# A change to a kernel

A Trainium2 kernel in raw Bass. Each change is traced through the code before it is run; then its result is given, and at the end why.

## The inputs

From the reference program:

~~~python
kernel_name = 'mk_prb_d1_jaxref_r8_c9dc63'
_drawn_inputs = setup_inputs
def setup_inputs(seed: int=0):
    np.random.seed(seed)
    _w = jnp.asarray
    def _L0_attn_setup():
        import jax, jax.numpy as jnp
        import numpy as np
        HEADS = 16
        SCALE = 8.0
        EPS = 1e-12
        def _l2norm(t):
            n = jnp.sqrt(jnp.sum(t * t, axis=-1, keepdims=True))
            return t / jnp.maximum(n, EPS)
        key = jax.random.key(seed)
        k0, k1, k2, k3, k4 = jax.random.split(key, 5)
        b, n, d = (1, 512, 128)
        w_scale = 1.0 / np.sqrt(d)
        return {'x': jax.random.normal(k0, (b, n, d), dtype=jnp.float32), 'Wq': jax.random.normal(k1, (d, d), dtype=jnp.float32) * w_scale, 'Wk': jax.random.normal(k2, (d, d), dtype=jnp.float32) * w_scale, 'Wv': jax.random.normal(k3, (d, d), dtype=jnp.float32) * w_scale, 'Wo': jax.random.normal(k4, (d, d), dtype=jnp.float32) * w_scale}
    _L0_attn_in = _L0_attn_setup()
    def _L0_ffn_setup():
        import jax, jax.numpy as jnp
        import numpy as np
        B, S, H, M, E, K = (4, 256, 128, 512, 8, 2)
        key = jax.random.key(seed)
        ks = jax.random.split(key, 6)
        x = jax.random.normal(ks[0], (B, S, H), dtype=jnp.float32)
        Wr = jax.random.normal(ks[1], (E, H), dtype=jnp.float32) * (1.0 / np.sqrt(H))
        W1 = jax.random.normal(ks[2], (E, M, H), dtype=jnp.float32) * np.sqrt(2.0 / (H + M))
        b1 = jax.random.normal(ks[3], (E, M), dtype=jnp.float32) * 1e-06
        W2 = jax.random.normal(ks[4], (E, H, M), dtype=jnp.float32) * np.sqrt(2.0 / (H + M))
        b2 = jax.random.normal(ks[5], (E, H), dtype=jnp.float32) * 1e-06
        return {'x': x, 'Wr': Wr, 'W1': W1, 'b1': b1, 'W2': W2, 'b2': b2}
    _L0_ffn_in = _L0_ffn_setup()
    _d = {'L0_attn_x': _L0_attn_in['x'], 'L0_attn_Wq': _L0_attn_in['Wq'], 'L0_attn_Wk': _L0_attn_in['Wk'], 'L0_attn_Wv': _L0_attn_in['Wv'], 'L0_attn_Wo': _L0_attn_in['Wo'], 'L0_ffn_Wr': _L0_ffn_in['Wr'], 'L0_ffn_W1': _L0_ffn_in['W1'], 'L0_ffn_b1': _L0_ffn_in['b1'], 'L0_ffn_W2': _L0_ffn_in['W2'], 'L0_ffn_b2': _L0_ffn_in['b2']}
    _x0 = _d['L0_attn_x']
    _d['L0_attn_x'] = jax.random.normal(jax.random.fold_in(jax.random.key(seed), 1), (16, 512, 128), dtype=_x0.dtype)
    del _x0
    return _d
def setup_inputs(seed=0):
    import zlib
    import numpy as np
    out = dict(_drawn_inputs(seed))
    spreads = {}
    factors = {}
    for name, (base, spread) in spreads.items():
        noise = np.random.default_rng([zlib.crc32(name.encode()), seed]).standard_normal(out[name].shape)
        drawn = base * np.exp(spread * noise) if base else spread * noise
        out[name] = jnp.asarray(drawn.astype(out[name].dtype))
    for name, factor in factors.items():
        out[name] = (out[name] * factor).astype(out[name].dtype)
    return out
~~~

## The kernel

This version passes the check below. Parts that the changes do not touch are left out, as marked.

~~~python
from contextlib import ExitStack
import concourse.bass as bass
from concourse import mybir
P = 128
ALU = mybir.AluOpType
ACT = mybir.ActivationFunctionType
AX = mybir.AxisListType
F32 = mybir.dt.float32
F16 = mybir.dt.float16
I32 = mybir.dt.int32
def build(nc, x, Wq, Wk, Wv, Wo, Wr, W1, b1, W2_, b2, out):
    NB, N, D = x.shape
    E, M, _ = W1.shape
    H, DH = 16, D // 16
    TB = N // P
    T = NB * TB
    QH, NQ = 4, H // 4
    MC = M // P
    TOPK = 2
    FJ = 2
    FT = FJ * P
    FSH = FT.bit_length() - 1
    FFN_TILES = (TOPK * NB * N + E * (FT - 1)) // FT
    SLOTS = FFN_TILES * FT
    HALF = NB // 2
    EARLY = (TOPK * HALF * N - E * (FT - 1) + FT - 1) // FT
    COVER = (TOPK * HALF * N + E * (FT - 1)) // FT
# ... lines 28 to 31 left out
    NQK = 2 * H
    WV0, WEND = E + 2 * D, E + 3 * D
    B1C, W2C, B2C = M, M + MC, 2 * M + MC
    WX = B2C + D
# ... lines 36 to 39 left out
    PARTS = [(0, 0, P, P, N - P), (0, 0, 0, 0, P), (1, 1, P, P, N - P), (3, 1, 0, 3 * P, P), (2, 4, 0, 2 * P, 2 * P)]
    KEPT = [0, 2, 1, 3, 4]
    VW = 2 * DH + 2
    with ExitStack() as ctx:
        def sb(name, shape, dt=F32):
            return ctx.enter_context(nc.sbuf_tensor(name, shape, dt))
        def sem(name):
            return ctx.enter_context(nc.semaphore(name))
        def sems(names):
            return [sem(n) for n in names.split()]
# ... lines 50 to 53 left out
        xn_rows = dram("xn_rows", [NB, N, D])
        xn_cols = dram("xn_cols", [NB, D, N])
        slot_x = dram("slot_x", [SLOTS + E * FT, D])
        slot_y = dram("slot_y", [SLOTS, D])
        identf = sb("identf", [P, P])
        identh = sb("identh", [P, P], F16)
        before = sb("before", [P, P], F16)
        ones = sb("ones", [P, P], F16)
        causal = sb("causal", [P, P])
        zeros = sb("zeros", [P, D])
        back = sb("back", [P, E])
# ... lines 65 to 71 stand in the diff
        xs = sb("xs", [P, 2, 2, TB, D])
        bst = sb("bst", [P, 2, TB, 6])
        mv = sb("mv", [P, 2, TB, 2])
        std = sb("std", [P, 2, TB])
        rstd = sb("rstd", [P, 2, TB])
        xns = sb("xns", [P, 2, TB, D])
        xts = sb("xts", [P, 2, 2, N])
# ... lines 79 to 85 left out
        sq = flat_prob[:, 2 * M:2 * M + 2 * TB * 2 * D].rearrange("p (s t c) -> p s t c", s=2, t=TB)
        hot = sb("hot", [P, TOPK, T, E])
        both = sb("both", [P, T, E], F16)
# ... lines 89 to 98 left out
        ends = sb("ends", [P, 3, E])
        begins = sb("begins", [P, 3, E])
        jumps = sb("jumps", [P, 2, E])
        tile_at = sb("tile_at", [P, 1])
        weight = sb("weight", [P, 3 * E])
        past = sb("past", [P, 3 * E])
        expert = sb("expert", [P, 1])
        pick = sb("pick", [P, P], F16)
        slots = sb("slots", [P, T, TOPK], I32)
        gate = sb("gate", [P, TOPK, T])
        tile_i = sb("tile_i", [P, FFN_TILES], I32)
        lastf = sb("lastf", [P, 4, E])
        last_i = sb("last_i", [P, E], I32)
        xt = sb("xt", [P, N])
        rnb = sb("rnb", [P, TB, NQK])
        qn = sb("qn", [P, NQK, DH])
# ... lines 115 to 125 stand in the diff
        mine = rows[:, 0, 1].rearrange("p t (u e) -> p (t u) e", e=E)
        place = rows[:, 1, 1].rearrange("p t (u e) -> p (t u) e", e=E)
        flat_rows = rows[:].rearrange("p a c t d -> p (a c t d)")
        half_sums = flat_rows[:, 0:512].rearrange("p (t h d) -> p t h d", t=TB, h=NQK)
# ... lines 130 to 134 left out
        ys = flat_xs[:, 4 * FT:6 * FT].rearrange("p (s j d) -> p s j d", s=2, j=FJ)
        hs = flat_prob[:, 0:2 * MC * FT].rearrange("p (s c n) -> p s c n", s=2, c=MC)
        ws = flat_prob[:, 2 * MC * FT:2 * MC * FT + 2 * WX].rearrange("p (s w) -> p s w", s=2)
        assert 2 * MC * FT + 2 * WX <= UN * UW and D == P and NB * TB * E == 512
# ... lines 139 to 144 stand in the diff
        xs_in, cols_out = [pair("xs_in0"), pair("xs_in1")], [pair("cols_out0"), pair("cols_out1")]
        stats, mv_ready, std_ready, rstd_ready, xn_ready = sems("stats mv_ready std_ready rstd_ready xn_ready")
        tr_done, xts_ready, joint_done, sq_ready, ss_ready = sems("tr_done xts_ready joint_done sq_ready ss_ready")
        norms_ready, zeroed, padded, halves, sel, selected = sems("norms_ready zeroed padded halves sel selected")
        wtr_done, wt_ready, btr_done, bt_ready = sems("wtr_done wt_ready btr_done bt_ready")
        r_step, counted, totals_read, placed = sems("r_step counted totals_read placed")
        lasts_ready, routed = sems("lasts_ready routed")
        residue_ready, later_ready = sems("residue_ready later_ready")
        gap_exp, = sems("gap_exp")
        pick_ready, picked, plan_ready = sems("pick_ready picked plan_ready")
        xt_in, proj_done, rn_done, qn_done, proj_evac = sems("xt_in proj_done rn_done qn_done proj_evac")
# ... lines 156 to 163 stand in the diff
        gelu_done, y_done, ys_ready = sems("gelu_done y_done ys_ready")
        block = ctx.enter_context(nc.Block())
        def some(count):
            return not isinstance(count, int) or count > 0
        def counted_by(eng, count):
            return count if isinstance(count, int) else eng.to_reg(count)
        def known(i, value):
            return isinstance(i, int) and i == value
# ... lines 172 to 187 left out
        def attention(eng, body, between):
            for b in range(3):
                body(b, b % 2)
            with eng.Fori(1, HALF // 2 - 1) as i:
                body(2 * i + 1, 1)
                body(2 * i + 2, 0)
            body(HALF - 1, 1)
            between()
            body(HALF, 0, second=True)
            with eng.Fori(HALF // 2, NB // 2 - 2) as i:
# ... lines 198 to 201 left out
            body(NB - 1, 1, second=True, last=True)
        def expert_tiles(eng, step):
            for k in range(4):
                step(k, k % 2)
            with eng.Fori(2, FFN_TILES // 2 - 1) as i:
                step(2 * i, 0)
                step(2 * i + 1, 1)
            for k in range(2 * (FFN_TILES // 2 - 1), FFN_TILES):
                step(k, k % 2)
        @block.sync
        def _(sp):
# ... lines 213 to 236 left out
                    load_x(i + 2, par)
            load_x(0, 0)
            sp.dma_start(wall[:, 0:E], Wr.rearrange("e d -> d e"), allow_slow_non_contiguous=True).then_inc(w_in, 16)
            sp.dma_start(wall[:, E:E + D], Wq).then_inc(w_in, 16)
# ... lines 241 to 247 stand in the diff
                    sp.wait_ge(proj_done, TB * b)
                sp.dma_start(xt[:], batch_cols(b)).then_inc(xt_in, 16)
            sp.wait_ge(cols_out[0][0], 16 * (NB // 4))
            load_xt(0)
            store(NB // 2 - 1, 1)
# ... lines 253 to 259 stand in the diff
            for s in range(2):
                for par in range(2):
                    sp.wait_ge(cols_out[par][s], 16 * (NB // 4))
                sp.wait_ge(rows_out[s], 16 * (NB // 2))
# ... lines 264 to 271 left out
            def turn_qk(b, t, par):
# ... lines 273 to 278 left out
                to = qks[:, par].rearrange("p s q n -> p (s q) n")[:, :, t * P:(t + 1) * P]
                sp.dma_start_transpose(to, dup[:, t].rearrange("p s h c -> p (s h c)")).then_inc(qk_turned[t], 16)
# ... lines 281 to 284 left out
            for e in range(E):
                k = sp.value_load(last_i[0:1, e:e + 1], min_val=0, max_val=FFN_TILES + E - 1)
                nothing = zeros[:].rearrange("p (a d) -> p a d", a=1).broadcast_to([P, FJ, D])
                sp.dma_start(tile_rows(slot_x, k), nothing).then_inc(padded, 16)
            def load_acc(first, tiles):
                acc_rows = x.rearrange("b (t p) d -> p (b t) d", p=P)
                sp.dma_start(acc[:, first:first + tiles, :], acc_rows[:, first:first + tiles, :]).then_inc(acc_in, 16)
# ... lines 292 to 295 left out
            def body(b, par, second=False, last=False):
                if not last:
                    for t in range(TB):
                        turn_qk(b + 1, t, 1 - par)
                if not (last or known(b, HALF - 1)):
# ... lines 301 to 305 left out
                else:
                    if not known(b, HALF):
# ... lines 308 to 310 left out
                        store_out(b - HALF - 1)
# ... lines 312 to 319 left out
            def between():
                for j in range(2):
                    sp.wait_ge(moved[j], 8 * MOVES * HALF)
                for k in range(3):
                    load_tile(k, k % 2)
                load_rows(HALF + 1, 1)
                def step(k, s):
# ... lines 327 to 329 left out
                    if not isinstance(k, int) or k + 3 < FFN_TILES:
# ... lines 331 to 333 left out
                    if known(k, 3):
                        load_xt(HALF + 1)
                    if isinstance(k, int) and k < 4:
                        load_acc(T // 2 + T // 8 * k, T // 8)
                    if isinstance(k, int) and k % 3 == 1 and HALF + 1 + k // 3 < NB and k > 3:
                        load_rows(HALF + 1 + k // 3, (HALF + 1 + k // 3) % 2)
                for k in range(2 * ((EARLY - 1) // 2)):
                    step(k, k % 2)
                with sp.Fori((EARLY - 1) // 2, FFN_TILES // 2 - 1) as i:
                    step(2 * i, 0)
                    step(2 * i + 1, 1)
                for k in range(2 * (FFN_TILES // 2 - 1), FFN_TILES):
                    step(k, k % 2)
                store_tile(FFN_TILES - 1, (FFN_TILES - 1) % 2)
            attention(sp, body, between)
            sp.wait_ge(combined, MOVES * NB)
            store_out(NB - 2)
            store_out(NB - 1)
            sp.wait_ge(stored, 16 * NB)
# ... lines 353 to 358 stand in the diff
            pool.memset(causal[:], 1.0)
            pool.memset(v[:], 0.0)
            pool.iota(consti[:, 0:E], pattern=[[-1, E]], base=E, channel_multiplier=0)
            pool.iota(consti[:, E:], pattern=[[1, 1]], base=0, channel_multiplier=FT)
            pool.memset(upto[:], 0.0)
            pool.memset(weight[:], 1.0)
            pool.memset(ones[:], 1.0).then_inc(made, 1)
            pool.wait_ge(made, 1)
            for m in (identf, identh):
# ... lines 368 to 374 left out
            pool.tensor_copy(tile_at[:], consti[:, E:])
            pool.memset(weight[:, E - 1:E], 1.0 - E)
            pool.memset(weight[:, 2 * E - 1:2 * E], 1.0 - E)
            pool.memset(weight[:, 3 * E - 1:3 * E], 0.0)
            pool.memset(v[:, :, :, DH:DH + 1], 1.0)
            pool.memset(cnt[:], 0.0).then_inc(made, 1)
            pool.wait_ge(residue_ready, 2)
            for c in range(T * E // P):
                same = residue[:].rearrange("p (a e) -> p a e", a=1).broadcast_to([P, T, E])
# ... lines 384 to 386 left out
            def sum_squares(i):
                for s in range(2):
                    b = 2 * i + s
                    src = sq[:, s].rearrange("p t (h d) -> p t h d", d=DH)
# ... lines 391 to 396 left out
                    pool.tensor_tensor(half_sums, src[:, :, :, 0:4], src[:, :, :, 4:8], ALU.add).then_inc(halves, 1)
                    pool.wait_ge(halves, 2 * b + 1)
                    pool.tensor_tensor(quarter_sums, half_sums[:, :, :, 0:2], half_sums[:, :, :, 2:4], ALU.add)\
# ... lines 400 to 403 left out
                    pool.tensor_tensor(sums[:, s], quarter_sums[:, :, :, 0], quarter_sums[:, :, :, 1], ALU.add)\
# ... lines 405 to 444 left out
            def mask_first(n, w):
                exps_done(UN * n + 3)
                p = prob[:, w % 2, 0:2, :].rearrange("p u (r c) -> p (u r) c", r=2)[:, :, 0:P]
                pool.affine_select(out=p, in_=p, compare_op=ALU.is_ge, fill=0.0, base=0,
                                   pattern=[[0, QH], [1, P]], channel_multiplier=-1).then_inc(masked, 1)
            def body(b, par, second=False, last=False):
                if known(b, HALF):
                    for s in range(2):
                        pool.wait_ge(y_out[s], 16 * ((FFN_TILES + 1 - s) // 2))
                for w in range(NQ):
                    n = NQ * b + w
                    for half in range(2):
                        if half == 0:
# ... lines 458 to 461 left out
                        slot = 2 * w + half
# ... lines 463 to 468 left out
                        if last:
# ... lines 470 to 472 left out
            def between():
                with pool.Fori(HALF // 2, NB // 2) as i:
# ... lines 475 to 482 left out
                with pool.Fori(1, HALF // 2) as i:
# ... lines 484 to 488 left out
        def _(act):
# ... lines 490 to 493 left out
            def squares(i, s):
                for t in range(TB):
# ... lines 496 to 499 left out
                    act.activation(sq[:, s, t, :], psum[:, 2 + t, E:WV0], ACT.Square)
                    act.copy(logits[:, at(tile), :], psum[:, 2 + t, 0:E].rearrange("p (a e) -> p a e", a=1))\
# ... lines 502 to 507 left out
            def step(i, par, j):
                for s in range(2):
# ... lines 510 to 513 left out
                    act.copy(xts[:, par, s], psum[:, s, :]).then_inc(xts_ready, 1)
# ... lines 515 to 522 left out
                for k in range(2):
                    act.wait_ge(wtr_done, 2 * i + k + 1)
                    w = wexp[:, at(i), k * W2C:k * W2C + M]
                    act.copy(w, psum[:, 6 + k, :].rearrange("p (a m) -> p a m", a=1)).then_inc(wt_ready, 1)
            deviation(0)
            stage_a(act, step)
            for s in range(2):
# ... lines 530 to 540 stand in the diff
                    for u in range(UN):
                        act.wait_ge(scored, UN * n + u + 1)
                        if u == 0:
                            if some(n - 1):
# ... lines 545 to 552 stand in the diff
                        act.wait_ge(hid_done, 2 * k + c // 2 + 1)
                    if c == 0:
                        if some(k - 1):
                            act.wait_ge(y_done, k - 1)
# ... lines 557 to 568 stand in the diff
            def joint(i, par):
                for s in range(2):
                    pe.wait_ge(xts_ready, 2 * i + s + 1)
                    for t in range(TB):
                        tile = TB * (2 * i + s) + t
                        if some(tile - TB + 1):
                            pe.wait_ge(sq_ready, tile - TB + 1)
                        pe.matmul(psum[:, 2 + t, 0:WV0], xts[:, par, s, t * P:(t + 1) * P], wall[:, 0:WV0],
                                  start=True, stop=True).then_inc(joint_done, 1)
            def step(i, par, j):
                for s in range(2):
# ... lines 580 to 582 left out
                    for t in range(TB):
                        mm = pe.transpose(psum[:, s, t * P:(t + 1) * P], xns[:, s, t, :], identf[:])
                    mm.then_inc(tr_done, 1)
# ... lines 586 to 592 left out
                for c in range(MC):
                    mm = pe.transpose(psum[:, 6, c * P:(c + 1) * P], w1n[:, c, :], identf[:])
                mm.then_inc(wtr_done, 1)
                for c in range(MC):
                    mm = pe.transpose(psum[:, 7, c * P:(c + 1) * P], w2n[:, c * P:(c + 1) * P], identf[:])
                mm.then_inc(wtr_done, 1)
            stage_a(pe, step)
            def project(b, t):
# ... lines 601 to 605 left out
                if not known(b, 0):
                    pe.wait_ge(proj_evac, tile - 1)
                bank = psum[:, t, :] if known(b, 0) else psum[:, 5 + t % 2, :]
                pe.matmul(bank[:, 0:3 * D], xt[:, t * P:(t + 1) * P], wall[:, E:WEND],
                          start=True, stop=True).then_inc(proj_done, 1)
            pairs = [v[:, i].rearrange("p (m j) x -> p m (j x)", j=2) for i in range(2)]
            def scores(b, par, w, u):
# ... lines 613 to 622 left out
                elif u % 2 == 0:
                    parts = [(q, 0, 0, 0, N)]
                else:
                    parts = [(q, 1, P, P, N - P), (q, 3, 0, 3 * P, P)]
                for q, kt, col, first, cols in parts:
                    for r in range(2):
                        g = 64 * r + 32 * (w % 2)
                        mm = pe.matmul(s[:, r * N + col:r * N + col + cols], qks[g:g + 32, par, 1, q, kt * P:(kt + 1) * P],
                                       qks[g:g + 32, par, 0, q, first:first + cols], start=True, stop=True)
                mm.then_inc(scored, 1)
            def weigh(b, par, w, parts):
                n, odd = NQ * b + w, w % 2
# ... lines 635 to 642 stand in the diff
                    if i == 2:
                        pe.wait_ge(masked, 3 * n + 3)
                    if i == 4:
                        pe.wait_ge(masked2, n + 1)
                    for g in range(QH):
                        ch, r = g // 2, g % 2
                        u = slot if slot == 4 else slot + 2 * ch
# ... lines 650 to 678 stand in the diff
            joint(NB // 2 - 1, 1)
            pe.wait_ge(sq_ready, T)
            project(0, 2)
            project(0, 3)
            pe.wait_ge(b1_in, 16)
            pe.wait_ge(wt_ready, 2 * (NB // 2))
            pe.transpose(psum[:, 6, 0:E * MC], b1n[:], identf[0:E * MC, 0:E * MC]).then_inc(btr_done, 1)
            pe.wait_ge(selected, T // ST)
            flat_both = both[:].rearrange("p t e -> p (t e)")
            for c in range(T * E // P):
                mm = pe.matmul(ps_o[:, c * P:(c + 1) * P], flat_both[:, c * P:(c + 1) * P], ones[:],
                               start=True, stop=True)
            mm.then_inc(counted, 1)
            pe.wait_ge(totals_read, 1)
            pe.wait_ge(later_ready, 1)
            for c in range(T * E // P):
                mm = pe.matmul(ps_o[:, E:2 * E], totals[:, c, :], residue[:], start=(c == 0), stop=(c == T * E // P - 1))
            for c in range(T * E // P // 2):
                mm = pe.matmul(ps_o[:, 0:E], totals[:, c, :], residue[:], start=(c == 0),
                               stop=(c == T * E // P // 2 - 1))
            mm.then_inc(counted, 1)
            pe.matmul(ps_pc, before[:], flat_both, start=True, stop=False)
            for c in range(T * E // P):
                mm = pe.matmul(ps_pc, totals[:, c, :], later[:, c].rearrange("p t e -> p (t e)"),
                               start=False, stop=(c == T * E // P - 1))
            mm.then_inc(placed, 1)
            pe.wait_ge(bt_ready, 1)
            pe.wait_ge(proj_evac, TB)
            def body(b, par, second=False, last=False):
                if known(b, HALF):
                    pe.wait_ge(gelu_done, MC * FFN_TILES)
                    pe.wait_ge(ys_ready, FFN_TILES)
                for w in range(NQ):
# ... lines 712 to 733 stand in the diff
                            pe.wait_ge(proj_evac, TB * (b + 1))
                            if known(b, 0):
                                pe.wait_ge(routed, 1)
                        weigh(*before_this, [0])
                    scores(b, par, w, 2)
                    if weighs:
                        weigh(*before_this, [1, 2])
                    if not last:
                        if w == 1:
# ... lines 743 to 755 stand in the diff
                            project(b + 1, 0)
                        elif w == 1:
                            project(b + 1, 2)
            def between():
# ... lines 760 to 766 stand in the diff
                    if some(k - 1):
                        pe.wait_ge(xgt_ready, k - 1)
                    for j in range(FJ):
                        mm = pe.transpose(psum[:, 4 + s, j * P:(j + 1) * P], xg[:, s, j, :], identf[:])
                    mm.then_inc(xgtr_done, 1)
                def hidden(k, s):
# ... lines 773 to 776 left out
                    for c in range(MC):
                        mm = pe.matmul(psum[:, 2 * s + c // 2, (c % 2) * FT:(c % 2 + 1) * FT],
                                       ws[:, s, c * P:(c + 1) * P], xgt[:, s, :], start=True, stop=True)
                        if c % 2:
                            mm.then_inc(hid_done, 1)
                def outputs(k, s):
# ... lines 783 to 786 left out
                    for j in range(FJ):
                        for c in range(MC):
                            mm = pe.matmul(psum[:, 6 + s, j * D:(j + 1) * D], hs[:, s, c, j * P:(j + 1) * P],
                                           ws[:, s, W2C + c * D:W2C + (c + 1) * D],
                                           start=(c == 0), stop=(c == MC - 1))
                    mm.then_inc(y_done, 1)
                turn_x(0, 0)
                def step(k, s):
                    if not isinstance(k, int) or k + 1 < FFN_TILES:
                        turn_x(k + 1, 1 - s)
                    hidden(k, s)
                    if not known(k, 0):
                        outputs(k - 1, 1 - s)
                expert_tiles(pe, step)
# ... lines 801 to 809 stand in the diff
        def _(dve):
            back_t = back[:].rearrange("p (a e) -> p a e", a=1).broadcast_to([P, ST, E])
            def by_expert(ap):
                return ap.rearrange("p (t a) -> p t a", a=1).broadcast_to([P, ST, E])
            def select(h, c):
# ... lines 815 to 825 left out
                dve.tensor_reduce(top[:, c], src, AX.X, ALU.max).then_inc(sel, 1)
# ... lines 827 to 829 left out
                dve.tensor_tensor(mark[:], mark[:], back_t, ALU.mult).then_inc(sel, 1)
                dve.wait_ge(sel, k + 3)
                dve.tensor_reduce(rank[:, c], mark[:], AX.X, ALU.max).then_inc(sel, 1)
# ... lines 833 to 835 left out
                if c == 0:
                    dve.scalar_tensor_tensor(out=spent[:], in0=hot[:, 0, tiles, :], scalar=-3.0e38, in1=src,
                                             op0=ALU.mult, op1=ALU.add).then_inc(sel, 1)
                else:
                    dve.tensor_tensor(both[:, tiles, :], hot[:, 0, tiles, :], hot[:, 1, tiles, :], ALU.add)
                    dve.tensor_tensor(gap[:, tiles], top[:, 1], top[:, 0], ALU.subtract).then_inc(selected, 1)
            def statistics(i, par, j):
# ... lines 843 to 858 left out
                for s in range(2):
# ... lines 860 to 862 left out
                    dve.tensor_scalar(mv[:, s, :, 1], mv[:, s, :, 1], LN_EPS, None, ALU.add).then_inc(mv_ready, 1)
            def normalise(i, par):
                for s in range(2):
# ... lines 866 to 868 left out
                    dve.reciprocal(rstd[:, s], std[:, s]).then_inc(rstd_ready, 1)
# ... lines 870 to 874 left out
                    for t in range(TB):
                        ins = dve.tensor_scalar(xns[:, s, t, :], xs[:, par, s, t, :], mv[:, s, t, 0:1],
                                                rstd[:, s, t:t + 1], ALU.subtract, ALU.mult)
# ... lines 878 to 890 left out
            dve.tensor_reduce(mark[:, 0, :], identf[:].rearrange("p (j e) -> p e j", e=E), AX.X, ALU.add)\
# ... lines 892 to 900 left out
            def scale_of(b):
# ... lines 902 to 906 left out
                dve.reciprocal(rnb[:], rnb[:]).then_inc(rn_done, 1)
            def prepare(b, par, t):
                tile = TB * b + t
                if t == 0:
                    dve.wait_ge(rn_done, 2 * b + 2)
                    if some(NQ * (b - 1)):
                        dve.wait_ge(pv_done, NQ * (b - 1))
# ... lines 914 to 918 left out
                bank = psum[:, t, :] if known(b, 0) else psum[:, 5 + t % 2, :]
                scale = rnb[:, t, :].rearrange("p (h a) -> p h a", a=1).broadcast_to([P, NQK, DH])
                dve.tensor_tensor(qn[:], bank[:, 0:2 * D].rearrange("p (h d) -> p h d", d=DH), scale, ALU.mult)\
                    .then_inc(qn_done, 1)
                dve.tensor_copy(v[:, par, t * H:(t + 1) * H, 0:DH], bank[:, 2 * D:3 * D].rearrange("p (h d) -> p h d", d=DH))\
                    .then_inc(proj_evac, 1)
# ... lines 925 to 927 left out
                def twice(ap):
                    return ap.rearrange("p h (a d) -> p h a d", a=1).broadcast_to([P, H, 2, DH])
                q32, k32 = twice(qn[:, 0:H, :]), twice(qn[:, H:NQK, :])
# ... lines 931 to 943 left out
            dve.tensor_copy(wexp[:, :, B1C:W2C], psum[:, 6, 0:E * MC].rearrange("p (e c) -> p e c", e=E))\
                .then_inc(bt_ready, 1)
            dve.wait_ge(counted, 1)
            dve.tensor_copy(totals.rearrange("p c n -> p (c n)"), ps_o).then_inc(totals_read, 1)
# ... lines 948 to 950 left out
            def stepped(ins):
                ins.then_inc(r_step, 1)
                dve.wait_ge(r_step, next_step())
            stepped(dve.tensor_copy(counts[:], ps_o[:, 0:2 * E].rearrange("p (c e) -> p c e", c=2)))
            dve.tensor_copy(cnti[:, 0], counts[:, 0])
            stepped(dve.tensor_scalar(cnti[:, 1:3], counts[:], float(FT - 1), None, ALU.add))
            stepped(dve.tensor_scalar(cnti[:], cnti[:], FSH, FSH, ALU.logical_shift_right, ALU.logical_shift_left))
            stepped(dve.tensor_copy(upto[:, 1:4], cnti[:]))
            sizes = cnt[:, 1, :, E:]
            stepped(dve.tensor_tensor(sizes, upto[:, 1:4], upto[:, 0:3], ALU.subtract))
            level, shift = 1, 1
            while shift < E:
                stepped(dve.tensor_tensor(cnt[:, level + 1, :, E:], cnt[:, level, :, E:],
                                          cnt[:, level, :, E - shift:2 * E - shift], ALU.add))
# ... lines 965 to 967 left out
            dve.tensor_copy(ends[:, 0], running[:, 0])
            dve.tensor_scalar(ends[:, 1], running[:, 1], whole, None, ALU.add)
            stepped(dve.tensor_scalar(ends[:, 2], running[:, 2], whole, part, ALU.add, ALU.add))
            dve.tensor_tensor(begins[:], ends[:], sizes, ALU.subtract)
# ... lines 972 to 974 left out
            stepped(dve.tensor_tensor(lastf[:, 0], ends[:, 1], ends[:, 0], ALU.subtract))
            dve.tensor_tensor(begins[:], begins[:], upto[:, 0:3], ALU.subtract)
            stepped(dve.tensor_tensor(lastf[:, 0], lastf[:, 0], mark[:, 0, :], ALU.mult))
            dve.tensor_tensor(jumps[:], begins[:, 1:3], begins[:, 0:2], ALU.subtract)
            stepped(dve.tensor_tensor(lastf[:, 0], lastf[:, 0], ends[:, 0], ALU.add))
            stepped(dve.tensor_tensor(lastf[:, 2], ends[:, 2], lastf[:, 0], ALU.subtract))
            stepped(dve.tensor_tensor(lastf[:, 2], lastf[:, 2], mark[:, 1, :], ALU.mult))
            stepped(dve.tensor_tensor(lastf[:, 0], lastf[:, 0], lastf[:, 2], ALU.add))
            stepped(dve.tensor_scalar(lastf[:, 0], lastf[:, 0], 1.0 / FT, -1.0, ALU.mult, ALU.add))
            stepped(dve.tensor_tensor(lastf[:, 2], lastf[:, 0], back[:], ALU.add))
            stepped(dve.scalar_tensor_tensor(out=lastf[:, 3], in0=lastf[:, 2], scalar=-float(FFN_TILES + E),
                                             in1=lastf[:, 1], op0=ALU.add, op1=ALU.mult))
            dve.scalar_tensor_tensor(out=last_i[:], in0=lastf[:, 3], scalar=float(FFN_TILES + E), in1=back[:],
                                     op0=ALU.add, op1=ALU.subtract).then_inc(lasts_ready, 1)
            dve.wait_ge(placed, 1)
            dve.wait_ge(norms_ready, NB)
            for h in range(2):
                some_tiles = slice(h * T // 2, (h + 1) * T // 2)
                ranks = ps_pc.rearrange("p (t e) -> p t e", e=E)[:, some_tiles, :]
                def of_half(ap):
                    return ap[:, h:h + 1, :].broadcast_to([P, T // 2, E])
                dve.tensor_tensor(logits[:, some_tiles, :], ranks, of_half(upto[:, 1:3]), ALU.is_ge)
                stepped(dve.tensor_tensor(place[:, some_tiles, :], ranks, of_half(begins), ALU.add))
                stepped(dve.tensor_tensor(logits[:, some_tiles, :], logits[:, some_tiles, :], of_half(jumps), ALU.mult))
                stepped(dve.tensor_tensor(place[:, some_tiles, :], place[:, some_tiles, :], logits[:, some_tiles, :],
                                          ALU.add))
            for c in range(TOPK):
                dve.tensor_tensor(mine, hot[:, c], place, ALU.mult).then_inc(r_step, 1)
                dve.wait_ge(r_step, next_step())
                with nc.allow_low_precision(reason="one number that isn't zero, and whole"):
                    dve.tensor_reduce(slots[:, :, c], mine, AX.X, ALU.add).then_inc(r_step, 1)
                dve.wait_ge(r_step, next_step())
# ... lines 1007 to 1035 stand in the diff
                    dve.wait_ge(combined, combines)
                if known(b, 0):
                    dve.wait_ge(acc_in, 16)
                a = acc[:, at(TB * b, TB), :]
                dve.tensor_tensor(a, ps_pa.rearrange("p (t d) -> p t d", t=TB), a, ALU.add).then_inc(added, 1)
            def combine(m, j, part):
                for o in part:
# ... lines 1043 to 1053 left out
                    dve.scalar_tensor_tensor(out=a, in0=r, scalar=gate[:, c, at(TB * m + t)], in1=a,
                                             op0=ALU.mult, op1=ALU.add).then_inc(combined, 1)
            def body(b, par, second=False, last=False):
                for w in range(NQ):
                    n = NQ * b + w
                    if not (w == 0 and (known(b, 0) or known(b, HALF))):
                        mask2(n - 1, (w - 1) % NQ)
                    if w == 0:
                        if not last:
# ... lines 1063 to 1095 stand in the diff
                dve.reciprocal(gate[:, 0], gapx[:, 1]).then_inc(r_step, 1)
                dve.wait_ge(r_step, next_step())
                dve.tensor_tensor(gate[:, 1], gate[:, 0], gapx[:, 0], ALU.mult).then_inc(r_step, 1)
                dve.wait_ge(r_step, next_step())
                dve.wait_ge(b2_in, 16)
                dve.wait_ge(bt_ready, 1)
                dve.wait_ge(wt_ready, 2 * (NB // 2))
                dve.wait_ge(pv_done, NQ * HALF - 1)
                def copy_w1(k, s):
                    e = dve.value_load(tile_i[0:1, at(k)], min_val=0, max_val=E - 1)
# ... lines 1106 to 1115 left out
                def copy_x(k, s):
# ... lines 1117 to 1119 left out
                    dve.tensor_copy(xgt[:, s, :], psum[:, 4 + s, 0:FT]).then_inc(xgt_ready, 1)
                def copy_y(k, s):
# ... lines 1122 to 1124 left out
                    bias = ws[:, s:s + 1, B2C:WX].broadcast_to([P, FJ, D])
                    dve.tensor_tensor(ys[:, s], psum[:, 6 + s, 0:FT].rearrange("p (j d) -> p j d", j=FJ), bias, ALU.add)\
# ... lines 1127 to 1130 left out
                def step(k, s):
                    more = not isinstance(k, int) or k + 1 < FFN_TILES
# ... lines 1133 to 1144 left out
                dve.wait_ge(added, HALF - 1)
                with dve.Fori(0, HALF // 2) as i:
# ... lines 1147 to 1149 left out
                for k in range(BACK0 + 3 * HALF, FFN_TILES):
                    step(k, k % 2)
                copy_y(FFN_TILES - 1, (FFN_TILES - 1) % 2)
                dve.wait_ge(acc_in, 16 * 5)
# ... lines 1154 to 1163 stand in the diff
def kernel(**inputs):
    import numpy as _np
    import concourse.bacc as _bacc
    from concourse.bass_utils import run_bass_kernel_spmd as _run
# ... lines 1168 to 1178 left out
~~~

## The check

Each version is built for the chip and then run in the instruction-level simulator with its race detector on. The run must end, and the outputs must be finite and agree with the reference within bounds. A version can fail by a data race, a semaphore race, a deadlock, NaN or inf, wrong values, a read of memory that it has not written, or a refusal by the build. The simulator fills memory that was never written with NaN and refuses most reads of bytes that still belong to an earlier tile. The race detector takes semaphore waits and drains, with what follows from them, as order. Queue order serves between TensorE's matmuls and transposes, except in the row-tile case below; on another engine it does not order a compute instruction's write after an earlier compute instruction's read, whatever the distance. It also counts as data races, when nothing orders them, two engines on one PSUM bank and 32-partition quadrant, reads included; two matmuls from different row tiles of one tiling mode into one bank and quadrant; and two Pool instructions in which different Q7 cores both read or both write the same 16 partitions, the cores being counted from each operand's start partition. A wait on an engine's compute instruction covers its earlier compute instructions. Most reads of SBUF or PSUM bytes last written under another tensor's name are refused, padding included.

## Change 1, to the kernel above

~~~diff
--- before.py
+++ after.py
@@ -65,7 +65,7 @@
         consti = sb("consti", [P, E + 1], I32)
         residue = sb("residue", [P, E], F16)
         wall = sb("wall", [P, WEND])
-        wo = sb("wo", [P, D])
+        wo = sb("wo", [P, 2, D])
         wexp = sb("wexp", [P, E, WX])
         b1n = sb("b1n", [E * MC, P])
         acc = sb("acc", [P, T, D])
@@ -115,11 +115,11 @@
         dup = sb("dup", [P, TB, 2, H, 4 * DH], F16)
         qks = sb("qks", [P, 2, 2, NQ, N], F16)
         v = sb("v", [P, 2, TB * H, VW])
-        rs = sb("rs", [P, TB, QH, 2])
-        turn = sb("turn", [P, 3 * N])
-        osb = turn[:, 0:N]
-        on = turn[:, N:2 * N].rearrange("p (t d) -> p t d", t=TB)
-        ot = turn[:, 2 * N:3 * N]
+        rs = sb("rs", [P, N // 32, 2])
+        turn = sb("turn", [P, 4 * N])
+        by_token = turn[:, 0:N]
+        divided = turn[:, 2 * N:3 * N]
+        ot = [turn[:, N:2 * N], turn[:, 3 * N:4 * N]]
         later = turn[:, 0:T * E * T * E // P // 2].bitcast(F16).rearrange("p (c t e) -> p c t e", t=T, e=E)
         idx = sb("idx", [P, 2, TB, TOPK], I32)
         rows = sb("rows", [P, 2, TOPK, TB, D])
@@ -139,6 +139,8 @@
         psum = ctx.enter_context(nc.psum_tensor("psum", [P, 8, 512], F32))
         score = [psum[:, 2 * s:2 * s + 2, :].rearrange("p a b -> p (a b)") for s in range(2)]
         ps_o, ps_pa, ps_pc = psum[:, 4, :], psum[:, 5, :], psum[:, 7, :]
+        ps_octet = [ps_o, ps_pc]
+        ps_pick = psum[:, 6, 3 * D:3 * D + FFN_TILES]
         made, zero_made = sems("made zero_made")
         w_in, wv_in, acc_in, b1_in, b2_in, wn_in = sems("w_in wv_in acc_in b1_in b2_in wn_in")
         rows_out = pair("rows_out")
@@ -156,8 +158,8 @@
         hi_done, dup_done = sems("hi_done dup_done")
         qk_turned = [sem(f"qk_turned{t}") for t in range(TB)]
         scored, exp_done, masked, masked2 = sems("scored exp_done masked masked2")
-        pv_done, o_evac, otr_done = sems("pv_done o_evac otr_done")
-        rs_done, norm_done, ontr_done, ot_ready = sems("rs_done norm_done ontr_done ot_ready")
+        pv_done, o_evac, wo_in = sems("pv_done o_evac wo_in")
+        rs_done, norm_done, ot_ready = sems("rs_done norm_done ot_ready")
         outp_done, added, idx_ready, combined, stored = sems("outp_done added idx_ready combined stored")
         rows_in, moved, xg_in, y_out = pair("rows_in"), pair("moved"), pair("xg_in"), pair("y_out")
         xgtr_done, xgt_ready, w1_ready, w2_ready, hid_done = sems("xgtr_done xgt_ready w1_ready w2_ready hid_done")
@@ -241,7 +243,6 @@
             sp.dma_start(wall[:, E + D:WV0], Wk).then_inc(w_in, 16)
             load_x(1, 1)
             sp.dma_start(wall[:, WV0:WEND], Wv).then_inc(wv_in, 16)
-            sp.dma_start(wo[:], Wo).then_inc(wv_in, 16)
             stage_a(sp, step)
             def load_xt(b):
                 if some(TB * b):
@@ -253,7 +254,11 @@
             sp.dma_start(b1n[:], b1.rearrange("e (c m) -> (e c) m", m=P)).then_inc(b1_in, 16)
             b2_all = b2.rearrange("e d -> (e d)").rearrange("(a e d) -> a e d", a=1, e=E).broadcast_to([P, E, D])
             sp.dma_start(wexp[:, :, B2C:WX], b2_all).then_inc(b2_in, 16)
-            sp.wait_ge(zero_made, 1)
+            sp.wait_ge(zero_made, 3)
+            for k in range(H):
+                half, g, j = k // (2 * QH), k // 2 % QH, k % 2
+                r = 32 * g + (DH + 1) * j
+                sp.dma_start(wo[r:r + DH, half, :], Wo[DH * k:DH * (k + 1), :]).then_inc(wo_in, 16)
             spare = slot_x.rearrange("(u p) d -> p u d", p=P)[:, TOPK * T:SLOTS // P, :]
             nothing = zeros[:].rearrange("p (a d) -> p a d", a=1).broadcast_to([P, SLOTS // P - TOPK * T, D])
             sp.dma_start(spare, nothing).then_inc(zeroed, 16)
@@ -353,6 +358,8 @@
         @block.gpsimd
         def _(pool):
             pool.memset(zeros[:], 0.0).then_inc(zero_made, 1)
+            pool.memset(wo[:], 0.0).then_inc(zero_made, 1)
+            pool.memset(divided, 0.0).then_inc(zero_made, 1)
             pool.memset(identf[:], 1.0)
             pool.memset(identh[:], 1.0)
             pool.memset(before[:], 1.0)
@@ -530,11 +537,6 @@
                 squares(NB // 2 - 1, s)
             roots(NB // 2 - 2)
             roots(NB // 2 - 1)
-            def copy_o(k):
-                act.wait_ge(pv_done, 2 * k + 2)
-                if some(k):
-                    act.wait_ge(otr_done, k)
-                act.copy(osb, ps_o).then_inc(o_evac, 1)
             def body(b, par, second=False, last=False):
                 for q in range(NQ):
                     n = NQ * b + q
@@ -545,8 +547,6 @@
                                 act.wait_ge(pv_done, n - 1)
                         act.activation(prob[:, q % 2, KEPT[u], :], score[(q + u) % 2], ACT.Exp,
                                        scale=SCALE / UP ** 2).then_inc(exp_done, 1)
-                        if u == 3 and q % 2 == 0 and not (q == 0 and (known(b, 0) or known(b, HALF))):
-                            copy_o(2 * b + q // 2 - 1)
             def gelus(k, s):
                 for c in range(MC):
                     if c % 2 == 0:
@@ -557,12 +557,10 @@
                     act.activation(hs[:, s, c, :], psum[:, 2 * s + c // 2, (c % 2) * FT:(c % 2 + 1) * FT],
                                    ACT.Gelu, bias=ws[:, s, B1C + c:B1C + c + 1]).then_inc(gelu_done, 1)
             def between():
-                copy_o(2 * HALF - 1)
                 act.wait_ge(selected, T // ST)
                 act.activation(gapx[:, 0, :], gap[:], ACT.Exp).then_inc(gap_exp, 1)
                 expert_tiles(act, gelus)
             attention(act, body, between)
-            copy_o(2 * NB - 1)
         @block.tensor
         def _(pe):
             pe.wait_ge(made, 2)
@@ -635,8 +633,8 @@
                 for i in parts:
                     kt, slot, col, first, cols = PARTS[i]
                     if i == 0:
-                        if not odd and some(2 * b + w // 2):
-                            pe.wait_ge(o_evac, 2 * b + w // 2)
+                        if not odd and some(2 * b + w // 2 - 1):
+                            pe.wait_ge(o_evac, 2 * b + w // 2 - 1)
                         pe.wait_ge(exp_done, UN * n + 3)
                     if i == 1:
                         pe.wait_ge(masked, 3 * n + 2)
@@ -650,29 +648,20 @@
                         c = r * N + col + (ch * cols if slot == 4 else 0)
                         pair = QH * (w // 2) + g
                         lhs = pairs[par][:, kt * H // 2 + pair, odd * (DH + 1):odd * (DH + 1) + VW]
-                        mm = pe.matmul(ps_o[32 * g:32 * g + VW, first:first + cols], lhs,
+                        mm = pe.matmul(ps_octet[w // 2][32 * g:32 * g + VW, first:first + cols], lhs,
                                        prob[:, w % 2, KEPT[u], c:c + cols], start=(i == 0 and not odd),
                                        stop=(i == 4 and odd == 1), skip_group_check=True)
                 if parts[-1] == 4:
                     mm.then_inc(pv_done, 1)
-            def turn_o(k):
-                pe.wait_ge(o_evac, k + 1)
-                for t in range(TB):
-                    mm = pe.transpose(ps_pc[:, t * P:(t + 1) * P], osb[:, t * P:(t + 1) * P], identf[:])
-                mm.then_inc(otr_done, 1)
-            def turn_on(b):
-                pe.wait_ge(norm_done, 2 * (b + 1))
-                for t in range(TB):
-                    mm = pe.transpose(ps_pc[:, t * P:(t + 1) * P], on[:, t, :], identf[:])
-                mm.then_inc(ontr_done, 1)
             def out_project(b, projected):
-                pe.wait_ge(ot_ready, b + 1)
+                pe.wait_ge(ot_ready, 2 * b + 2)
                 pe.wait_ge(proj_evac, projected)
                 for t in range(TB):
-                    mm = pe.matmul(ps_pa[:, t * D:(t + 1) * D], ot[:, t * P:(t + 1) * P], wo[:],
-                                   start=True, stop=True)
+                    for half in range(2):
+                        mm = pe.matmul(ps_pa[:, t * D:(t + 1) * D], ot[half][:, t * P:(t + 1) * P], wo[:, half, :],
+                                       start=(half == 0), stop=(half == 1))
                 mm.then_inc(outp_done, 1)
-            pe.wait_ge(wv_in, 32)
+            pe.wait_ge(wv_in, 16)
             pe.wait_ge(xts_ready, NB)
             project(0, 0)
             project(0, 1)
@@ -712,22 +701,9 @@
                     weighs = not (w == 0 and (known(b, 0) or known(b, HALF)))
                     before_this = (b, par, w - 1) if w else (b - 1, 1 - par, NQ - 1)
                     scores(b, par, w, 0)
-                    if w == 1 and not known(b, 0):
-                        if some(2 * b - 1):
-                            pe.wait_ge(norm_done, 2 * b - 1)
-                        turn_o(2 * b - 1)
-                    elif w == 3:
-                        if some(2 * b):
-                            pe.wait_ge(norm_done, 2 * b)
-                        if some(b):
-                            pe.wait_ge(ot_ready, b)
-                        else:
-                            pe.wait_ge(plan_ready, 1)
-                        turn_o(2 * b)
-                    if known(b, 0) and w == 1:
+                    if known(b, 1) and w == 1:
                         pe.wait_ge(pick_ready, 1)
-                        pe.matmul(ps_pc[:, 0:FFN_TILES], pick[:], identh[:, 0:FFN_TILES], start=True, stop=True)\
-                            .then_inc(picked, 1)
+                        pe.matmul(ps_pick, pick[:], identh[:, 0:FFN_TILES], start=True, stop=True).then_inc(picked, 1)
                     scores(b, par, w, 1)
                     if weighs:
                         if w == 1:
@@ -743,13 +719,13 @@
                             project(b + 1, 1)
                         elif w == 2:
                             project(b + 1, 3)
-                    if w == 3 and not known(b, 0):
-                        out_project(b - 1, TB * (b + 1) if last else TB * (b + 2))
                     scores(b, par, w, 3)
                     if weighs:
                         weigh(*before_this, [3, 4])
-                    if w == 1 and not known(b, 0):
-                        turn_on(b - 1)
+                    if w == 2 and not known(b, 0):
+                        if known(b, 1):
+                            pe.wait_ge(wo_in, 16 * H)
+                        out_project(b - 1, TB * (b + 1) if last else TB * (b + 2))
                     scores(b, par, w, 4)
                     if not last:
                         if w == 0:
@@ -760,7 +736,6 @@
                 weigh(HALF - 1, 1, NQ - 1, range(5))
                 pe.wait_ge(o_evac, 2 * HALF)
                 pe.wait_ge(proj_evac, TB * (HALF + 1))
-                pe.wait_ge(norm_done, 2 * HALF - 1)
                 pe.wait_ge(added, HALF - 1)
                 def turn_x(k, s):
                     pe.wait_ge(xg_in[s], 8 * (k - s) + 16)
@@ -801,9 +776,6 @@
                 outputs(FFN_TILES - 1, (FFN_TILES - 1) % 2)
             attention(pe, body, between)
             weigh(NB - 1, 1, NQ - 1, range(5))
-            pe.wait_ge(norm_done, 2 * NB - 1)
-            turn_o(2 * NB - 1)
-            turn_on(NB - 1)
             pe.wait_ge(added, NB - 1)
             out_project(NB - 1, TB * NB)
         @block.vector
@@ -1007,29 +979,40 @@
             dve.memset(ps_o, 0.0).then_inc(r_step, 1)
             dve.wait_ge(r_step, next_step())
             dve.sem_inc(routed, 1)
-            stepped(dve.tensor_scalar(past[:], ends[:].rearrange("p c e -> p (c e)"), tile_at[:], None, ALU.is_le))
-            stepped(dve.tensor_tensor(past[:], past[:], weight[:], ALU.mult))
-            stepped(dve.tensor_reduce(expert[:], past[:], AX.X, ALU.add))
-            dve.tensor_scalar(pick[:], ones[:], expert[:], None, ALU.mult).then_inc(pick_ready, 1)
+            def pick_tiles():
+                stepped(dve.tensor_scalar(past[:], ends[:].rearrange("p c e -> p (c e)"), tile_at[:], None, ALU.is_le))
+                stepped(dve.tensor_tensor(past[:], past[:], weight[:], ALU.mult))
+                stepped(dve.tensor_reduce(expert[:], past[:], AX.X, ALU.add))
+                dve.tensor_scalar(pick[:], ones[:], expert[:], None, ALU.mult).then_inc(pick_ready, 1)
             def write_plan():
                 dve.wait_ge(picked, 1)
-                dve.tensor_copy(tile_i[:], ps_pc[:, 0:FFN_TILES]).then_inc(plan_ready, 1)
+                dve.tensor_copy(tile_i[:], ps_pick).then_inc(plan_ready, 1)
             def mask2(n, q):
                 dve.wait_ge(exp_done, UN * (n + 1))
                 p = prob[:, q % 2, QH, :].rearrange("p (g c) -> p g c", g=QH)[:, :, 0:P]
                 dve.tensor_tensor(p, p, causal[:].rearrange("p (a c) -> p a c", a=1).broadcast_to([P, QH, P]), ALU.mult)\
                     .then_inc(masked2, 1)
-            def divide(k, half):
-                dve.wait_ge(otr_done, k + 1)
-                o = ps_pc.rearrange("p (t c x) -> p t c x", t=TB, c=QH)
+            by_block = by_token.rearrange("p (j r) -> p j r", r=32)
+            to_block = divided.rearrange("p (j r) -> p j r", r=32)
+            def heads_of(ap):
+                return ap[:, :, 0:VW].rearrange("p j (x y) -> p j x y", x=2)[:, :, :, 0:DH]
+            def divide(k, half, projected):
+                dve.wait_ge(pv_done, 2 * k + 2)
                 if some(k):
                     dve.wait_ge(norm_done, k)
-                dve.reciprocal(rs[:], o[:, :, :, DH:VW:DH + 1]).then_inc(rs_done, 1)
+                dve.transpose(by_token, ps_octet[half]).then_inc(o_evac, 1)
+                dve.wait_ge(o_evac, k + 1)
+                dve.reciprocal(rs[:], by_block[:, :, DH:VW:DH + 1]).then_inc(rs_done, 1)
                 dve.wait_ge(rs_done, k + 1)
-                to = on.rearrange("p t (h c j d) -> p t h c j d", h=2, c=QH, j=2)[:, :, half]
-                dve.tensor_tensor(to, o[:, :, :, 0:VW].rearrange("p t c (j y) -> p t c j y", j=2)[:, :, :, :, 0:DH],
-                                  rs[:].rearrange("p t c (j a) -> p t c j a", a=1).broadcast_to([P, TB, QH, 2, DH]),
+                if some(k):
+                    dve.wait_ge(ot_ready, k)
+                dve.tensor_tensor(heads_of(to_block), heads_of(by_block),
+                                  rs[:].rearrange("p j (x a) -> p j x a", a=1).broadcast_to([P, N // 32, 2, DH]),
                                   ALU.mult).then_inc(norm_done, 1)
+                dve.wait_ge(norm_done, k + 1)
+                if some(projected):
+                    dve.wait_ge(outp_done, projected)
+                dve.transpose(ot[half], divided).then_inc(ot_ready, 1)
             def add_attention(b, combines):
                 dve.wait_ge(outp_done, b + 1)
                 if some(combines):
@@ -1063,33 +1046,29 @@
                             scale_of(b + 1)
                             prepare(b + 1, 1 - par, 0)
                     elif w == 1:
-                        if not known(b, 0):
-                            divide(2 * b - 1, 1)
+                        if not (known(b, 0) or known(b, HALF)):
+                            divide(2 * b - 1, 1, b - 1)
                         if not last:
                             prepare(b + 1, 1 - par, 1)
-                        if not known(b, 0):
-                            dve.wait_ge(ontr_done, b)
-                            if some(b - 1):
-                                dve.wait_ge(outp_done, b - 1)
-                            dve.tensor_copy(ot, ps_pc).then_inc(ot_ready, 1)
                     elif w == 2:
                         if not last:
                             prepare(b + 1, 1 - par, 2)
                             prepare(b + 1, 1 - par, 3)
                     else:
-                        if some(b):
-                            dve.wait_ge(ontr_done, b)
-                        divide(2 * b, 0)
                         if not known(b, 0):
                             add_attention(b - 1, MOVES * b if second else 0)
+                        divide(2 * b, 0, b)
                     if second and not known(b, HALF) and w in (1, 2):
                         combine(b - 1, 1 - par, range(MOVES // 2 * (w - 1), MOVES // 2 * w))
                     if last and w == 3:
                         combine(b, par, range(MOVES))
-                    if known(b, 0) and w == 1:
+                    if known(b, 0) and w == 3:
+                        pick_tiles()
+                    if known(b, 1) and w == 1:
                         write_plan()
             def between():
                 mask2(NQ * HALF - 1, NQ - 1)
+                divide(2 * HALF - 1, 1, HALF - 1)
                 dve.wait_ge(gap_exp, 1)
                 dve.tensor_scalar(gapx[:, 1], gapx[:, 0], 1.0, None, ALU.add).then_inc(r_step, 1)
                 dve.wait_ge(r_step, next_step())
@@ -1154,10 +1133,7 @@
             attention(dve, body, between)
             n = NQ * NB
             mask2(n - 1, NQ - 1)
-            divide(2 * NB - 1, 1)
-            dve.wait_ge(ontr_done, NB)
-            dve.wait_ge(outp_done, NB - 1)
-            dve.tensor_copy(ot, ps_pc).then_inc(ot_ready, 1)
+            divide(2 * NB - 1, 1, NB - 1)
             add_attention(NB - 1, MOVES * NB)
 _INS = ["L0_attn_x", "L0_attn_Wq", "L0_attn_Wk", "L0_attn_Wv", "L0_attn_Wo", "L0_ffn_Wr", "L0_ffn_W1", "L0_ffn_b1",
         "L0_ffn_W2", "L0_ffn_b2"]
~~~

### Trace

1. The diff, in order.
 - `wo` becomes [P, 2, D]; `rs` becomes [P, 16, 2]; `turn` grows to 4N with `by_token` 0:N, `ot[0]` N:2N, `divided` 2N:3N and `ot[1]` 3N:4N.
 - PSUM: `ps_octet` = banks 4 and 7; `ps_pick` = bank 6, columns 384 on.
 - Semaphores: `wo_in` added, `otr_done` and `ontr_done` dropped; `wv_in` now counts 16.
 - SP: sixteen `wo` loads after `zero_made` 3. Pool: two more memsets.
 - ACT: `copy_o` removed.
 - PE: `weigh` alternates banks; `turn_o`, `turn_on` and the `plan_ready` wait removed; the pick matmul moves to b=1, w=1, into bank 6; `out_project` moves to w=2 with two K halves.
 - DVE: `pick_tiles` at b=0, w=3; `divide` with two 32x32 transposes; `write_plan` at b=1, w=1.

2. Who initialises `wo` and `divided`? Pool memsets both and then increments `zero_made` to 3. SP waits for 3 and loads rows r = 32g + 9j, and PE waits `wo_in` 256 = 16·16 at b=1, w=2, before the first `out_project`. `divided` is written by DVE only in `divide`, long after the `identf` reduction that needs later Pool work; the `made` wait for that read stands in lines left out. Unloaded rows of `wo` are zeros.

3. `later` covers 512·512/128/2 = 1024 floats, which is `turn[0:2N]`, thus `by_token` and `ot[0]`, not `divided`. Its reader is the `placed` matmul, and DVE waits `placed` before any `divide`. No overlap remains open.

4. Is the layout right? `v` pairs give 18 output rows per quadrant: 0-7 the even head, 8 its sum, 9-16 the odd head, 17 its sum. The Trainium skill's VectorE page says its transpose works on independent 32x32 blocks. So `by_block[32g+a, j, r]` is row r, token 32j+a; the reciprocal reads columns 8 and 17; the second transpose restores rows 32g+r. `wo` row 32g+9j, half k//8, holds head k, and `pair = QH*(w//2)+g` with parity gives the same head. Rows 18 to 31 of each quadrant enter `by_token` but not `divided`, and `divided` is zero there. Banks 4 and 7 are fully written beforehand, by `dve.memset(ps_o, 0.0)` and by the 512-column `placed` matmul. The values agree.

5. Bank reuse between octets. Octet k = 2b + w//2 waits `o_evac` ≥ k-1, so octet k-2 has been transposed out of the same bank. At k=0 and k=1 the `routed` wait covers DVE's memset and its rank reads from bank 7. In a middle trip b=5, DVE reads bank 7 for octet 9 at w=1 while PE fills bank 4; `o_evac` 9 came from octet 8 at b=4, w=3. Closed.

6. Cycles? `out_project(b-1)` at w=2 needs `ot_ready` 2b, from `divide(2b-1)` at DVE w=1, which needs `pv_done` 4b, completed by PE at w=0. It also needs `proj_evac` 4(b+2), from `prepare(b+1,3)` at DVE w=2, whose project is issued just before. DVE w=3 needs `outp_done` b, then `pv_done` 4b+2 from the weigh finished at w=2. At the turn, `divide(2*HALF-1, 1, HALF-1)` stands in DVE's `between` after PE's final weigh, and PE waits `o_evac` 2·HALF. At the end `divide(31,...)` follows the last weigh and feeds the last projection. No cycle.

7. `ot[0]` is overwritten by `divide(2b, 0, b)` after `outp_done` b; `ot[1]` by `divide(2b-1, 1, b-1)` after `outp_done` b-1. Both cover the last readers.

8. Bank 6 is now shared. FFN_TILES = (16384+2040)//256 = 71, so `ps_pick` takes columns 384:455 and `project` takes 0:384 of the same bank. The bytes are disjoint, but the check counts bank and quadrant. The Trainium skill's PSUM page states that different engines at disjoint columns of one bank and quadrant still collide.

9. Is the pick matmul ordered after DVE's last read of bank 6? That read is `prepare(1,3)`, at DVE b=0, w=2. `pick_ready` comes from `pick_tiles` at w=3, later on DVE, so the wait on it covers the read. Closed.

10. Is DVE's read of `ps_pick` ordered against PE's next bank 6 writes? DVE at b=1, w=1 runs `mask2(4)`, `divide(1,1,0)`, `prepare(2,1)`, then `write_plan()`. `project(2,1)` (tile 9, bank 6) finishes before `prepare(2,1)` reads it, so it also precedes `write_plan`. The next bank 6 write is `project(2,3)`, tile 11, at PE b=1, w=2. It waits `pe.wait_ge(proj_evac, tile - 1)` = 10. Count 10 is the increment of `prepare(2,1)`, tile 9, which stands before `write_plan` in DVE's queue. The wait can pass with `tile_i <- ps_pick` not yet run.

11. Does another wait on PE's path close it? Before `project(2,3)` in w=2 come scores 0 to 2 (no printed DVE wait) and `weigh(1, 1, 1, [0])` and `[1, 2]`: w=1 is odd so no `o_evac` wait, then `exp_done` from ACT and `masked` from Pool. `masked2` 6, whose increment follows `write_plan`, is awaited only at i=4, after `project(2,3)`. `masked2` 5 at w=1 comes from `mask2(4)`, before `write_plan`. The `wo_in` and `ot_ready` waits stand after the project. ACT's printed waits (`scored`, `pv_done`) lead back only to earlier PE work. The one PE wait on `plan_ready` was in the removed block. Part of `project` and `scores` is left out, but the removed wait was the printed guard for this read, and `added` has no increment until DVE w=3 of this batch.

12. Thus DVE reading bank 6 and a TensorE write to all four quadrants of bank 6 are unordered. `project(2,3)` writes no picked byte, so the values may well come out right in time, yet the detector counts the bank.

13. Weighing: layout, zero padding, octet alternation and the wait chain all close. The open place is `write_plan` against `project(2,3)` at b=1, with no printed order on any schedule. The forecast is a data race as a PSUM bank conflict.

Verdict before the run: it fails with a data race (chance of passing: 14 in 100).

### Result

The version failed with a data race.

~~~text
PsumBankConflict: PSUM bank conflict (core 0): PE WRITE(psum) and the earlier DVE READ(psum) both use PSUM bank 6, partitions 0-31, and nothing orders them: the earlier instruction is DVE instruction #405 and engine PE is only synchronized with DVE instructions through #400.
Prior Instruction I-7924 : DVE TensorCopy wait:S[picked]>=1 out=[dt.int32@tile_i_set:[[71, 128], [1, 71]]] in=[dt.float32@psum_set+3456:[[4096, 128], [1, 71]]]  update:S[plan_ready]++1
Current Instruction I-4354 :  PE Matmult wait:S[proj_evac]>=10 out=[dt.float32@psum_set+3072:[[4096, 128], [1, 384]]] in=[dt.float32@wall_set+8:[[392, 128], [1, 384]], dt.float32@xt_set+384:[[512, 128], [1, 128]]] start_tensor_calc=True stop_tensor_calc=True tile_size=(128, 128) tile_position=(0, 0)  update:S[proj_done]++1
~~~

## Trying a fix

Steps 10 to 12 found it. DVE instruction #405 is the `write_plan` read of bank 6; the PE Matmult waiting `proj_evac` >= 10 is `project(2, 3)`, tile 11, and that wait covers DVE only through #400. A PE wait on `plan_ready` before this projection supplies the order.

~~~diff
--- before.py
+++ after.py
@@ -719,4 +719,6 @@
                             project(b + 1, 1)
                         elif w == 2:
+                            if known(b, 1):
+                                pe.wait_ge(plan_ready, 1)
                             project(b + 1, 3)
                     scores(b, par, w, 3)
~~~

`plan_ready` rises with the read's completion, so `project(2, 3)` follows it. No cycle appears: `write_plan` needs `picked`, `divide(1, 1, 0)` and `prepare(2, 1)`, whose PE inputs were all issued by w=1. `project(2, 1)` is already ordered before the read through `proj_done`. Bank 5 at `project(b + 1, 0)` is covered by `masked2`, and `between` waits `o_evac`. The remaining risk is a fault in left-out lines or elsewhere in the new octet layout that this early stop hid. Chance of passing: 80 in 100.

The patched version passed the check.

The pass confirms the cause and shows no second fault behind it; the patched version was not run on a chip. The patch cures the fault: PE waits once, at b=1, for the copy's own increment, which holds `project(2, 3)` and the PE work behind it until that copy is done. The picked row stays in bank 6. That `project(2, 1)` precedes the read through `proj_done` rests on a left-out wait in `prepare`. No other printed place needs mending.

## Why change 1 failed

The deciding rule is that two engines on one bank and 32-partition quadrant conflict even at disjoint columns, unless something orders them. The check counts it, and the Trainium skill's PSUM page reports `PSUM_COLLISION` where the accesses overlap in time, with colliding reads mostly wrong. On a chip an overlap could corrupt `tile_i`; the matmul does not overwrite the picked bytes. Before the change the row lay in bank 7, and PE waited `plan_ready` 1 before `turn_o(0)`.

The trace in hindsight. The forecast was right. Steps 10 and 11 decided it, and both hold. The message shows the same wait value, the 71 columns and the offset 3456 = 6·512 + 384 that step 8 implies. Step 2 leaned on left-out lines for the `made` wait, and step 11 on partly left-out `project` and `scores`. The failing run settles step 11's doubt, since PE knew DVE only through #400. It does not settle step 2 or the later claims on `ot`, but the pass of the patched version agrees with them.

To carry over. When a change moves a small PSUM result into spare columns of a bank that another engine keeps refilling, find the next writer of that bank and quadrant after the result's read. Check that a wait in front of that writer leads back, directly or through other engines, to an increment on that read or on a later compute instruction or drain of its engine, not only to one just before it.
